# A change to a kernel

A Trainium2 kernel in raw Bass. Each change is traced through the code before it is run; then its result is given, and at the end why.

## The inputs

From the reference program:

~~~python
kernel_name = 'mk_prb_d1_jaxref_r8_8197c9'
_drawn_inputs = setup_inputs
def setup_inputs(seed: int=0):
    np.random.seed(seed)
    _w = jnp.asarray
    def _L0_attn_setup():
        import jax, jax.numpy as jnp
        import numpy as np
        D_MODEL = 256
        H = 16
        D_K = D_MODEL // H
        key = jax.random.key(seed)
        ks = jax.random.split(key, 9)
        b, n, d = (2, 256, D_MODEL)
        s = 1.0 / np.sqrt(d)
        return {'x': jax.random.normal(ks[0], (b, n, d), jnp.float32), 'Wq': jax.random.normal(ks[1], (d, d), jnp.float32) * s, 'bq': jax.random.normal(ks[2], (d,), jnp.float32) * 0.01, 'Wk': jax.random.normal(ks[3], (d, d), jnp.float32) * s, 'bk': jax.random.normal(ks[4], (d,), jnp.float32) * 0.01, 'Wv': jax.random.normal(ks[5], (d, d), jnp.float32) * s, 'bv': jax.random.normal(ks[6], (d,), jnp.float32) * 0.01, 'Wo': jax.random.normal(ks[7], (d, d), jnp.float32) * s, 'bo': jax.random.normal(ks[8], (d,), jnp.float32) * 0.01}
    _L0_attn_in = _L0_attn_setup()
    def _L0_ffn_setup():
        import jax, jax.numpy as jnp
        import numpy as np
        H = 256
        E = 16
        K = 4
        I = 176
        IS = 176 * 2
        B, S = (1, 128)
        key = jax.random.key(seed)
        ks = jax.random.split(key, 9)
        scale = 0.02
        return {'hidden_states': jax.random.normal(ks[0], (B, S, H), dtype=jnp.float32), 'gate_w': jax.random.normal(ks[1], (E, H), dtype=jnp.float32) * scale, 'w_gate': jax.random.normal(ks[2], (E, H, I), dtype=jnp.float32) * scale, 'w_up': jax.random.normal(ks[3], (E, H, I), dtype=jnp.float32) * scale, 'w_down': jax.random.normal(ks[4], (E, I, H), dtype=jnp.float32) * scale, 'sw_gate': jax.random.normal(ks[5], (H, IS), dtype=jnp.float32) * scale, 'sw_up': jax.random.normal(ks[6], (H, IS), dtype=jnp.float32) * scale, 'sw_down': jax.random.normal(ks[7], (IS, H), dtype=jnp.float32) * scale}
    _L0_ffn_in = _L0_ffn_setup()
    _d = {'L0_attn_x': _L0_attn_in['x'], 'L0_attn_Wq': _L0_attn_in['Wq'], 'L0_attn_bq': _L0_attn_in['bq'], 'L0_attn_Wk': _L0_attn_in['Wk'], 'L0_attn_bk': _L0_attn_in['bk'], 'L0_attn_Wv': _L0_attn_in['Wv'], 'L0_attn_bv': _L0_attn_in['bv'], 'L0_attn_Wo': _L0_attn_in['Wo'], 'L0_attn_bo': _L0_attn_in['bo'], 'L0_ffn_gate_w': _L0_ffn_in['gate_w'], 'L0_ffn_w_gate': _L0_ffn_in['w_gate'], 'L0_ffn_w_up': _L0_ffn_in['w_up'], 'L0_ffn_w_down': _L0_ffn_in['w_down'], 'L0_ffn_sw_gate': _L0_ffn_in['sw_gate'], 'L0_ffn_sw_up': _L0_ffn_in['sw_up'], 'L0_ffn_sw_down': _L0_ffn_in['sw_down']}
    _x0 = _d['L0_attn_x']
    _d['L0_attn_x'] = jax.random.normal(jax.random.fold_in(jax.random.key(seed), 1), (4, 1024, 256), dtype=_x0.dtype)
    del _x0
    return _d
def setup_inputs(seed=0):
    import zlib
    import numpy as np
    out = dict(_drawn_inputs(seed))
    spreads = {}
    factors = {'L0_attn_bq': 64.0,
     'L0_attn_bk': 64.0,
     'L0_attn_bv': 36.409,
     'L0_attn_bo': 39.848,
     'L0_ffn_gate_w': 8.0,
     'L0_ffn_w_gate': 8.0,
     'L0_ffn_w_up': 8.0,
     'L0_ffn_w_down': 7.998,
     'L0_ffn_sw_gate': 2.907,
     'L0_ffn_sw_up': 2.878,
     'L0_ffn_sw_down': 2.875,
     'L0_attn_Wq': 3.5,
     'L0_attn_Wk': 3.512,
     'L0_attn_Wv': 2.761}
    for name, (base, spread) in spreads.items():
        noise = np.random.default_rng([zlib.crc32(name.encode()), seed]).standard_normal(out[name].shape)
        drawn = base * np.exp(spread * noise) if base else spread * noise
        out[name] = jnp.asarray(drawn.astype(out[name].dtype))
    for name, factor in factors.items():
        out[name] = (out[name] * factor).astype(out[name].dtype)
    return out
~~~

## The kernel

This version passes the check below. Parts that the changes do not touch are left out, as marked.

~~~python
from contextlib import ExitStack
import concourse.bass as bass
from concourse import mybir
F32 = mybir.dt.float32
F16 = mybir.dt.float16
BF16 = mybir.dt.bfloat16
I32 = mybir.dt.int32
U32 = mybir.dt.uint32
ALU = mybir.AluOpType
ACT = mybir.ActivationFunctionType
AX = mybir.AxisListType
P = 128
XS = 64.0
WS = 256.0
HS = 8.0
PASSES = [(0, 0), (0, 1), (1, 0)]
# ... lines 17 to 23 left out
def token_mixer_with_experts(nc, x, wq, bq, wk, bk, wv, bv, wo, bo,
                             gate_w, w_gate, w_up, w_down, sw_gate, sw_up, sw_down, out):
    B, N, D = x.shape
    T = B * N
    E, _, I = w_gate.shape
    SH = sw_gate.shape[1] // I
    EW = E + SH
# ... lines 31 to 37 stand in the diff
    TPC = CH // P
    HG = H // 4
    NG = B * HG
    KT = N // P
    QC = N // CH
    UT = T * TOPK // P + E
    RS = UT * P
# ... lines 45 to 51 stand in the diff
    xcol_d = nc.dram_tensor("xcol_d", (TT, P, 4 * P), F16).ap()
    q_d = nc.dram_tensor("q_d", (B, HALVES, HG, 2, DK, 2, N), F16).ap()
    k_d = nc.dram_tensor("k_d", (B, HALVES, HG, 2, DK, 2, N), F16).ap()
    v_d = nc.dram_tensor("v_d", (B, HG, P, KT * VW), F32).ap()
    slot_d = nc.dram_tensor("slot_d", (RS, 2), I32).ap()
    acc_d = nc.dram_tensor("acc_d", (T + P, D), F32).ap()
    rsum_d = nc.dram_tensor("rsum_d", (2, 4, N), F32).ap()
    keep = ExitStack()
    with keep:
        def alloc(ctx):
            def sb(name, shape, dt=F32):
                return ctx.enter_context(nc.sbuf_tensor(name, shape, dt))
            def ps(name, shape, dt=F32):
                return ctx.enter_context(nc.psum_tensor(name, shape, dt))
            def sem(name):
                return ctx.enter_context(nc.semaphore(name))
            return sb, ps, sem
        sb, _, sem = alloc(keep)
        ident16 = sb("ident16", [P, P], F16)
# ... lines 71 to 77 stand in the diff
        logits = sb("logits", [P, TT, E])
        entry = sb("entry", [P, TT * TOPK, 2], I32)
        slot_i = sb("slot_i", [P, TT * TOPK], I32)
        tile_e = sb("tile_e", [1, UT], I32)
        Qs = sb("Qs", [P, NB, 2, N], F16)
        Ks = sb("Ks", [P, NB, 2, N], F16)
        Vs = sb("Vs", [P, NB, KT * VW + 2 * DK])
        qk_in = [sem(f"qk_in{i}") for i in range(NB)]
        v_in = [sem(f"v_in{i}") for i in range(NB)]
        s = Kernel()
        s.x, s.wq, s.bq, s.wk, s.bk, s.wv, s.bv, s.wo = x, wq, bq, wk, bk, wv, bv, wo
        s.bo, s.gate_w, s.w_gate, s.w_up, s.w_down, s.sw_gate, s.sw_up, s.sw_down = bo, gate_w, w_gate, w_up, w_down, sw_gate, sw_up, sw_down
        s.xf, s.out, s.xrow_d, s.xcol_d, s.q_d, s.k_d, s.v_d, s.slot_d = xf, out, xrow_d, xcol_d, q_d, k_d, v_d, slot_d
# ... lines 91 to 97 stand in the diff
        route(nc, s)
        attention_and_experts(nc, s)
class Kernel:
    pass
def wait_apart(eng, sem, value, passed):
    eng.wait_ge(sem, value)
    eng.sem_inc(passed, 1)
def load_keys_and_queries(sp, s, g):
    b, hg, buf = g // s.HG, g % s.HG, g % NB
    for e in range(2):
        for dst, src, blocks in ((s.Ks, s.k_d, ((0, 0), (1, 1), (2, 0))), (s.Qs, s.q_d, ((0, 0), (1, 0), (2, 1)))):
            for n, a in blocks:
                r = 64 * e + n * s.DK
                sp.dma_start(dst[r:r + s.DK, buf].rearrange("r j t -> r (j t)"),
                             src[b, a, hg, e].rearrange("r j t -> r (j t)")).then_inc(s.qk_in[buf], 16)
QK_LOADS = 12
def load_values(sp, s, g):
    b, hg, buf = g // s.HG, g % s.HG, g % NB
# ... lines 116 to 122 stand in the diff
    with ExitStack() as ctx:
        sb, ps, sem = s.alloc(ctx)
        w32 = sb("w32", [P, 3, HC, D])
        g32 = sb("g32", [E, D])
        w16 = sb("w16", [P, 3, 2, HC, D], F16)
        gT32 = sb("gT32", [P, HC, E])
        g16 = sb("g16", [P, 2, HC, E], F16)
# ... lines 130 to 136 stand in the diff
        XT = sb("XT", [P, 2, TPC, 2, HC, P], F16)
        st6 = sb("st6", [P, TPC, 6])
        mv = sb("mv", [P, TPC, 2])
# ... lines 140 to 145 left out
        F2 = sb("F2", [P, 4, HALVES, CH], F16)
        V = sb("V", [P, HG * TPC * 4, DK + 1])
        Vg = V[:, :, :].rearrange("p (g j h) e -> p g j h e", g=HG, j=TPC)
        tp = [ps(f"tp{i}", [P, 2, 4 * P], F16) for i in range(2)]
        qk = [ps(f"qk{i}", [P, CH]) for i in range(2)]
        vp = [ps(f"vp{i}", [P, 2, D]) for i in range(2)]
        lg = ps("lg", [P, TPC, E])
        gt = ps("gt", [P, HC, E])
        sp_passed = sem("sp_passed"); dve_passed = sem("dve_passed")
        const_set = sem("const_set"); const_made = sem("const_made"); wo_clear = sem("wo_clear"); wo_in = sem("wo_in")
        gu_in = [sem(f"gu_in{i}") for i in range(EPC)]; hi_made = sem("hi_made"); lo_made = sem("lo_made")
        w_in = sem("w_in"); w_scaled = sem("w_scaled"); b_in = sem("b_in"); w_hi = sem("w_hi"); w_lo = sem("w_lo"); v_ones = sem("v_ones"); k_ones = sem("k_ones"); half_made = sem("half_made"); b_scaled = sem("b_scaled")
        gt_done = sem("gt_done"); gt_out = sem("gt_out")
        x_in = [sem("x_in0"), sem("x_in1")]
        stats = sem("stats"); aggr = sem("aggr"); ve_done = sem("ve_done"); rv_done = sem("rv_done")
        rstd_done = sem("rstd_done"); nw_done = sem("nw_done"); xn_done = sem("xn_done"); xhi = sem("xhi"); xlo = sem("xlo")
        turned = sem("turned"); xt_done = sem("xt_done")
        qk_done = sem("qk_done"); f1_done = sem("f1_done"); f2_done = sem("f2_done"); v_done = sem("v_done"); v_out = sem("v_out")
        lg_done = sem("lg_done"); lg_out = sem("lg_out")
        xr_st = sem("xr_st"); xt_st = sem("xt_st"); qk_st = [sem(f"qk_st{i}") for i in range(4)]; v_st = sem("v_st")
# ... lines 166 to 179 left out
        def _(sp):
# ... lines 181 to 189 left out
            sp.dma_start(bvb[:, :], s.bv.rearrange("(a n) -> a n", a=1).broadcast_to([P, D])).then_inc(b_in, 16)
            sp.wait_ge(wo_clear, 1)
            for hg in range(HG):
                for h in range(4):
                    r = (4 * hg + h) * DK
                    sp.dma_start(s.woP[32 * h:32 * h + DK, hg, :], s.wo[r:r + DK, :]).then_inc(wo_in, 16)
            sp.dma_start(s.woP[DK:DK + 1, 0, :], s.bo.rearrange("(a n) -> a n", a=1)).then_inc(wo_in, 16)
# ... lines 197 to 200 left out
            def step(c, p, first, last):
# ... lines 202 to 204 left out
                for i in range(4):
# ... lines 206 to 208 left out
                    sp.dma_start(dst[bass.ds(b, 1), :, 2 * m:2 * m + 2, :, :, :, p * CH:(p + 1) * CH]
# ... lines 210 to 212 left out
                wait_apart(sp, v_out, 2 * HG * (c + 1), sp_passed)
                b = c // 2 if isinstance(c, int) else (c - p) // 2
                w = TPC * s.VW
                sp.dma_start(s.v_d[bass.ds(b, 1), :, :, p * w:(p + 1) * w].rearrange("o g p x -> p (o g) x"),
                             V[:, :, :].rearrange("p (g x) e -> p g (x e)", g=HG)).then_inc(v_st, 16)
            store_rows(0, 0)
            over_steps(sp, step)
            sp.wait_ge(wo_in, 16 * (4 * HG + 1))
            sp.wait_ge(xr_st, 16 * NCH)
            sp.wait_ge(xt_st, 16 * NCH)
            for i in range(4):
                sp.wait_ge(qk_st[i], 16 * NCH)
            sp.wait_ge(v_st, 16 * NCH)
        @block.gpsimd
        def _(pool):
            def load_x(p, src):
                pool.dma_start(X[:, p], src.rearrange("(j p) d -> p j d", p=P)).then_inc(x_in[p], 16)
# ... lines 230 to 243 stand in the diff
                last = pool.affine_select(out=t[:, :], in_=t[:, :], compare_op=ALU.not_equal, fill=1.0, base=0,
                                          pattern=[[-1, P]], channel_multiplier=1)
            last.then_inc(const_made, 1)
            for n in range(SH):
                c = slice(n * I, (n + 1) * I)
                load_expert(n, s.sw_gate[:, c], s.sw_up[:, c], s.sw_down[c, :])
            pool.memset(V[:, :, DK:DK + 1], 1.0).then_inc(v_ones, 1)
# ... lines 251 to 256 left out
            def halves(t, compare, fill, sign):
                for e in range(2):
                    part = t[64 * e:64 * e + 64]
                    pool.affine_select(out=part, in_=part, compare_op=compare, fill=fill, base=0,
# ... lines 261 to 267 left out
            pool.affine_select(out=s.keepk[:, :], in_=s.keepk[:, :], compare_op=ALU.is_ge, fill=0.0, base=0,
                               pattern=[[1, P]], channel_multiplier=-1).then_inc(const_made, 1)
            pool.wait_ge(const_made, 2)
            def step(c, p, first, last):
                if not last:
                    pool.wait_ge(xn_done, TPC * (c + 1))
# ... lines 274 to 280 stand in the diff
        def one(t):
            return t.rearrange("p o c n -> p (o c) n")
# ... lines 283 to 289 stand in the diff
                act.wait_ge(rv_done, c + 1)
                act.activation(rstd[:, :], rv[:, :], ACT.Sqrt, scale=XS * XS).then_inc(rstd_done, 1)
            def rows_high(c, p):
                for j in range(TPC):
# ... lines 294 to 296 left out
                    act.activation(XR[:, p, j, 0], XN[:, j], ACT.Copy).then_inc(xhi, 1)
            def columns(c, p):
                for j in range(TPC):
                    if j % 2 == 0:
                        act.wait_ge(turned, TPC * c + j + 2)
                    if j == 0 and not (isinstance(c, int) and c < 2):
                        act.wait_ge(xt_st, 16 * (c - 1))
                        act.wait_ge(v_done, 2 * (c - 1))
# ... lines 305 to 313 stand in the diff
                act.wait_ge(qk_done, 4 * c + i + 1)
                if i >= 2 or not (isinstance(c, int) and c == 0):
                    act.wait_ge(f2_done, 4 * c + i - 1)
                bias = bqk[:, i // 2, i % MO:i % MO + 1]
                act.activation(F[:, i % 2], qk[i % 2][:, :], ACT.Identity, scale=QS / (XS * WS), bias=bias)
                if not (isinstance(c, int) and c == 0):
                    act.wait_ge(qk_st[i], 16 * c)
                act.activation(F2[:, i, 0], qk[i % 2][:, :], ACT.Identity, scale=QS / (XS * WS),
                               bias=bias).then_inc(f1_done, 1)
            def step(c, p, first, last):
# ... lines 324 to 331 left out
                if more(p, last):
                    columns(c + 1, 1 - p)
                act.wait_ge(lg_done, c + 1)
                act.activation(s.logits[:, bass.ds(c * TPC, TPC), :], lg[:, :, :], ACT.Copy,
                               scale=1.0 / (XS * WS)).then_inc(lg_out, 1)
# ... lines 337 to 339 left out
            for i in range(2):
                for h in range(HC):
                    to = F[:, i, h * D:(h + 1) * D].rearrange("p (g e r j) -> p e g r j", g=HG, e=2, j=2)
                    of = w32[:, i, h].rearrange("p (g j e r) -> p e g r j", g=HG, e=2, j=2)
                    for e in range(2):
                        act.activation(to[:, e], of[:, e], ACT.Copy, scale=WS).then_inc(w_scaled, 1)
            for i in range(2):
                act.wait_ge(w_scaled, 2 * HC * (i + 1))
                act.activation(flat(w16[:, i, 0]), F[:, i], ACT.Copy).then_inc(w_hi, 1)
            act.activation(w16[:, 2, 0], w32[:, 2], ACT.Copy, scale=WS).then_inc(w_hi, 1)
            act.wait_ge(gt_out, 1)
            act.activation(g16[:, 0], gT32[:, :, :], ACT.Copy, scale=WS).then_inc(w_hi, 1)
# ... lines 352 to 358 left out
        def _(dve):
# ... lines 360 to 375 left out
            def normalise(c, p):
# ... lines 377 to 379 left out
                newton(c, 2, dve.tensor_scalar(nw[:, 2], nw[:, 1], -0.5 / (XS * XS), 1.5, ALU.mult, ALU.add))
                newton(c, 3, dve.tensor_tensor(rfin[:, :], rstd[:, :], nw[:, 2], ALU.mult))
                if not (isinstance(c, int) and c == 0):
                    dve.wait_ge(xlo, TPC * c)
                for j in range(TPC):
                    dve.tensor_scalar(XN[:, j], X[:, p, j], mv[:, j, 0:1], rfin[:, j:j + 1],
                                      ALU.subtract, ALU.mult).then_inc(xn_done, 1)
            def rows_low(c, p):
                for j in range(TPC):
                    dve.wait_ge(xhi, TPC * c + j + 1)
                    dve.tensor_tensor(XR[:, p, j, 1], XN[:, j], XR[:, p, j, 0], ALU.subtract).then_inc(xlo, 1)
            def low_half(c, i):
                dve.wait_ge(f1_done, 4 * c + i + 1)
                dve.tensor_tensor(F2[:, i, 1], F[:, i % 2], F2[:, i, 0], ALU.subtract).then_inc(f2_done, 1)
            def values(c, i):
# ... lines 395 to 397 left out
                for g in range(HG):
                    gc = slice(4 * g * DK, 4 * (g + 1) * DK)
                    dve.scalar_tensor_tensor(
                        out=Vg[:, g, 2 * i:2 * i + 2, :, 0:DK],
                        in0=vp[i][:, :, gc].rearrange("p j (h e) -> p j h e", h=4), scalar=1.0 / (XS * WS),
# ... lines 403 to 415 stand in the diff
                    variances(c + 1, 1 - p)
                low_half(c, 0)
                low_half(c, 1)
# ... lines 419 to 431 left out
            for i in range(2):
                dve.wait_ge(w_hi, i + 1)
                dve.tensor_tensor(flat(w16[:, i, 1]), F[:, i], flat(w16[:, i, 0]), ALU.subtract).then_inc(w_lo, 1)
            dve.wait_ge(w_hi, 3)
            dve.scalar_tensor_tensor(out=w16[:, 2, 1], in0=w32[:, 2], scalar=WS, in1=w16[:, 2, 0],
                                     op0=ALU.mult, op1=ALU.subtract).then_inc(w_lo, 1)
            dve.wait_ge(w_hi, 4)
            dve.scalar_tensor_tensor(out=g16[:, 1], in0=gT32[:, :, :], scalar=WS, in1=g16[:, 0],
                                     op0=ALU.mult, op1=ALU.subtract).then_inc(w_lo, 1)
            dve.wait_ge(b_in, 16 * (2 * HG + 2))
            dve.tensor_scalar(bqk[:, :, :], bqk[:, :, :], QS, None, ALU.mult).then_inc(b_scaled, 1)
# ... lines 443 to 448 left out
        def _(pe):
            def turn(c, p):
# ... lines 451 to 460 left out
            def step(c, p, first, last):
# ... lines 462 to 484 left out
                for i in range(2):
                    if began:
                        pe.wait_ge(v_out, 2 * HG * c)
# ... lines 488 to 495 left out
            pe.wait_ge(b_in, 16 * (2 * HG + 2))
# ... lines 497 to 503 left out
def route(nc, s):
    TT, E, TOPK, UT, RS = s.TT, s.E, s.TOPK, s.UT, s.RS
    with ExitStack() as ctx:
        sb, ps, sem = s.alloc(ctx)
# ... lines 508 to 550 left out
        const = sem("r_const"); step = sem("r_step"); expd = sem("r_exp"); mm = sem("r_mm")
        routed = sem("routed"); zeroed = sem("zeroed"); c0 = sem("r_c0")
# ... lines 553 to 556 left out
        def _(pool):
# ... lines 558 to 566 left out
            pool.iota(s.entry[:, :, 0], [[P, TT], [0, TOPK]], base=0, channel_multiplier=1).then_inc(c0, 1)
            pool.wait_ge(c0, 3)
            pool.dma_start(s.xrow_d[s.T:s.T + P, :], zrow[:, :]).then_inc(zeroed, 16)
# ... lines 570 to 575 left out
        def _(sp):
# ... lines 577 to 580 left out
        def _(act):
# ... lines 582 to 584 left out
        def _(pe):
# ... lines 586 to 594 left out
        def _(dve):
            done = [0]
            def then(ins):
                done[0] += 1
                ins.then_inc(step, 1)
                dve.wait_ge(step, done[0])
# ... lines 601 to 641 left out
            then(dve.tensor_tensor(base[:, :], tend[:, :], tiles_f[:, :], ALU.subtract))
            then(dve.tensor_scalar(base[:, :], base[:, :], float(P), None, ALU.mult))
# ... lines 644 to 646 left out
            then(dve.tensor_tensor(pk[:, :, :, :], place[:, :, :].rearrange("p (a t) e -> p a t e", a=1)
                                   .broadcast_to([P, TOPK, TT, E]), hot[:, :, :, :], ALU.mult))
# ... lines 649 to 653 left out
            then(dve.tensor_scalar(pt_f[:, :], pf, float(UT), None, ALU.mult))
            then(dve.scalar_tensor_tensor(out=slot_f[:, :], in0=hi_f[:, :], scalar=1.0 - P * UT, in1=pt_f[:, :],
                                          op0=ALU.mult, op1=ALU.add))
            then(dve.tensor_copy(s.slot_i[:, :], slot_f[:, :]))
            dve.wait_ge(mm, 5)
            dve.tensor_copy(s.tile_e[:, :], te_p[:, :, :].rearrange("p c t -> p (c t)")[:, 0:UT]).then_inc(routed, 1)
# ... lines 660 to 666 stand in the diff
        sb, ps, sem = s.alloc(ctx)
        PB = 3
        probs = sb("probs", [P, PB, 4 * CH])
        part = sb("part", [P, 2, 2, 2, 2, KT])
        rmax = sb("rmax", [P, 2, 4 * KT])
        nm = sb("nm", [4 * KT, 2, 2, P], F16)
        oe = sb("oe", [P, QC, CH])
        sums = sb("sums", [P, 4 * N // P])
        recs = sb("recs", [P, 4 * N // P])
        rb = sb("rb", [P, QC, CH])
        OT = sb("OT", [P, HG, N])
        YA = sb("YA", [P, KT, D])
        slots = sb("slots", [P, UT, 2], I32)
        GB, AHEAD = 8, 10
        XG = sb("XG", [P, GB, 2, HC, P], F16)
        XC = sb("XC", [P, 2, 2, HC, P], F16)
        xs = sb("xs", [P, 2, D])
# ... lines 684 to 691 stand in the diff
        smp = ps("smp", [P, 2, CH])
        stp = ps("stp", [P, 2, CH])
        pvp = ps("pvp", [P, CH])
        gup = ps("gup", [P, CH])
        turn = ps("turn", [P, CH])
# ... lines 697 to 703 stand in the diff
        last_tiles = [stp[:, 0, 0:D], stp[:, 1, 0:D], gup[:, 0:D], turn[:, 0:D]]
        SLOTS = 20
        ST = TT - KT
        SU = ST * SH
        NV = TT * SH + UT
# ... lines 709 to 721 left out
        STEPS = [(q, t, max(0, t * P - q * CH)) for q in range(QC) for t in range((q + 1) * CH // P)]
        NST = len(STEPS)
        DIAG = [st for st, (q, t, _) in enumerate(STEPS) if t * P >= q * CH]
        SCP = []
        for st, (_, _, q0) in enumerate(STEPS):
            SCP += [(st, (0, 1))] if CH - q0 <= CH // 2 else [(st, (0,)), (st, (1,))]
        assert len(SCP) == SLOTS and MP == TURN
        LAST = [max(n for n, x in enumerate(SCP) if x[0] == st) for st in range(NST)]
# ... lines 730 to 741 left out
        def fixed_work(g, n):
            st, pairs = SCP[n]
# ... lines 744 to 768 left out
        def half_after(b, h):
            last = (b + 1) * HG * SLOTS + PROJECT_FROM + h * KT + KT - 2
            return max(v - 1 - SU for v in range(SU + 1, SU + UT + 1) if second_slot[v] <= last)
        HALF_AFTER = {half_after(b, h): (b, h) for b in range(B - 1) for h in range(2)}
        assert len(HALF_AFTER) == 2 * (B - 1)
        assert second_slot[NV - KT // 2 * SH] < (NG - 1) * SLOTS + LAST_FROM
# ... lines 775 to 779 left out
        ALL_ADDS = (1 + UT // 2 + len(HALF_AFTER), UT // 2)
        a_const = sem("a_const")
        smax_done = sem("smax_done"); red_done = sem("red_done"); rmax_done = sem("rmax_done")
        mT_done = sem("mT_done"); nm_a = sem("nm_a"); nm_done = sem("nm_done"); nm_in = sem("nm_in")
        st_done = sem("st_done"); exp_done = sem("exp_done"); pv_done = sem("pv_done"); oe_done = sem("oe_done")
        sums_in = sem("sums_in"); rec_done = sem("rec_done"); rec_st = sem("rec_st"); rb_in = sem("rb_in")
        ot_done = sem("ot_done"); wo_done = sem("wo_done"); ya_done = sem("ya_done")
        scattered = sem("scattered"); sl_in = sem("sl_in")
        xg_in = [sem(f"xg_in{i}") for i in range(GB)]
        xc_in = [sem("xc_in0"), sem("xc_in1")]; xs_in = [sem("xs_in0"), sem("xs_in1")]
# ... lines 790 to 796 stand in the diff
        @block.gpsimd
        def _(pool):
# ... lines 799 to 804 stand in the diff
            pool.dma_start(s.out[T:T + P, :], YA[:, 0]).then_inc(added[0], 16)
            for i in range(TT * TOPK):
                pool.indirect_dma_start(s.slot_d, bass.IndirectOffsetOnAxis(ap=s.slot_i[:, i:i + 1], axis=0),
                                        s.entry[:, i, :], None).then_inc(scattered, 16)
            pool.wait_ge(scattered, 16 * TT * TOPK)
# ... lines 810 to 812 left out
            def gather(r):
# ... lines 814 to 816 left out
                pool.indirect_dma_start(XG[:, q].rearrange("p a c t -> p (a c t)"), None, s.xrow_d,
                                        bass.IndirectOffsetOnAxis(ap=slots[:, r, 0:1], axis=0)).then_inc(xg_in[q], 16)
            def scatter_add(r):
# ... lines 820 to 822 left out
                pool.indirect_dma_start((s.out, s.acc_d)[r % 2], bass.IndirectOffsetOnAxis(ap=slots[:, r, 0:1], axis=0),
# ... lines 824 to 856 left out
        def _(sp):
# ... lines 858 to 870 left out
            def spread_reciprocals(g):
# ... lines 872 to 874 left out
                for h in range(4):
                    sp.dma_start(rb[32 * h:32 * h + 32].rearrange("p q c -> p (q c)"),
                                 s.rsum_d[g % 2, h:h + 1, :].broadcast_to([32, N])).then_inc(rb_in, 16)
            def shared_columns(t):
                if t >= 2:
                    sp.wait_ge(gu_done, SH * (t - 1))
                sp.dma_start(XC[:, t % 2].rearrange("p a c t -> p (a c t)"), s.xcol_d[t]).then_inc(xc_in[t % 2], 16)
            def late_columns(t):
                sp.wait_ge(xp_done, UT - GB + t - ST + 1)
# ... lines 884 to 903 left out
            sp.wait_ge(a_const, 2)
            sp.dma_start(s.acc_d.rearrange("(t p) d -> p t d", p=P),
                         YA[:, 0:1].broadcast_to([P, TT + 1, D])).then_inc(cleared, 16)
            sp.dma_start(s.out[ST * P:T, :], s.xf[ST * P:T, :]).then_inc(cleared, 16)
# ... lines 908 to 935 left out
        def _(pe):
            def masks(banks, col, mask, halves):
                for a, begin, end in halves:
                    for e in range(2):
                        rows = slice(64 * e, 64 * e + 64)
# ... lines 941 to 943 left out
            def max_piece(g, m, banks, reduced):
# ... lines 945 to 952 left out
                for i, (t, k0, w, col) in enumerate(blocks):
                    for e in range(2):
                        rows = slice(64 * e, 64 * e + STK)
# ... lines 956 to 962 left out
            def turn_max(g):
                pe.wait_ge(rmax_done, g + 1)
                pe.transpose(mxp, rmax[:, g % 2, :], s.ident[:, :]).then_inc(mT_done, 1)
            def score_piece(g, n):
                st, pairs = SCP[n]
# ... lines 968 to 974 left out
                for i, j in enumerate(pairs):
                    for e in range(2):
                        rows = slice(64 * e, 64 * e + STM)
# ... lines 978 to 981 left out
            def values(g, st):
# ... lines 983 to 989 left out
                if st in DIAG:
                    pe.wait_ge(masked, len(DIAG) * g + DIAG.index(st) + 1)
                else:
                    pe.wait_ge(exp_done, SLOTS * g + LAST[st] + 1)
                for h in range(4):
                    o = t * VW + h * (DK + 1)
                    last = pe.matmul(pvp[32 * h:32 * h + 32, q0:CH], Vs[:, buf, o:o + 2 * DK],
                                     probs[:, st % PB, h * w:(h + 1) * w], start=t == 0,
                                     stop=t == (q + 1) * CH // P - 1, tile_position=(0, 32 * h))
                last.then_inc(pv_done, 1)
            def project_groups(bank, t, begin, end):
                for hg in range(begin, end):
                    last = pe.matmul(bank, OT[:, hg, t * P:(t + 1) * P], s.woP[:, hg, :],
                                     start=hg == 0, stop=hg == HG - 1)
                return last
            def project(b, t, youts):
                if t == 0:
                    pe.wait_ge(ot_done, QC * HG * (b + 1) - (1 if b == B - 1 else 0))
# ... lines 1008 to 1011 left out
                project_groups(wop if b < B - 1 else early, t, 0, HG).then_inc(wo_done, 1)
            def spread_sums(q):
                pe.wait_ge(inverted, q + 1)
                if q == 0:
                    pe.wait_ge(nm_done, NG)
                    pe.wait_ge(sel_made, 1)
# ... lines 1018 to 1027 stand in the diff
                q = r % GB
                pe.wait_ge(xg_in[q], 16 * (r // GB + 1))
                pe.wait_ge(hl_done, turned_h[0])
                if turned_rows[0]:
                    pe.wait_ge(xc_done, turned_rows[0])
                for a in range(2):
                    for h in range(HC):
                        o = (a * HC + h) * P
# ... lines 1036 to 1040 left out
            def expert_of(v):
                return experts[v - SU] if shared_of(v) is None else E + v % SH
            def gate_up(v):
                if v:
                    pe.wait_ge(hf_done, v)
                u = shared_of(v)
                if u is not None:
                    x = u // SH
                    if u % SH == 0:
# ... lines 1050 to 1053 left out
                    columns = XC[:, x % 2] if x < ST else XG[:, x - ST]
                else:
                    x = v - SU
                    pe.wait_ge(xc_done, x + 1)
                    columns = XC[:, x % 2]
                e = expert_of(v)
# ... lines 1060 to 1066 stand in the diff
            def turn_h(v):
                pe.wait_ge(hf_done, v + 1)
                if v:
                    pe.wait_ge(hl_done, v)
# ... lines 1071 to 1093 stand in the diff
            for m in range(MP):
                max_piece(0, m, (smp, stp)[m % 2], m - 1)
            turn_max(0)
# ... lines 1097 to 1099 left out
            for g in range(NG):
                for n in range(SLOTS):
# ... lines 1102 to 1107 left out
                    if a is not None and z is not None:
# ... lines 1109 to 1140 left out
            for i in range(KT // 2):
                project_groups(last_tiles[i], KT // 2 + i, HG - 1, HG).then_inc(wo_done, 1)
        @block.vector
        def _(dve):
# ... lines 1145 to 1150 left out
            def close_max(g):
                p = g % 2
                dve.wait_ge(red_done, MP * (g + 1))
                dve.tensor_tensor(rmax[:, p, :], part[:, p, 0].rearrange("p e j t -> p (e j t)"),
                                  part[:, p, 1].rearrange("p e j t -> p (e j t)"), ALU.max).then_inc(rmax_done, 1)
            def send_to_rows(g):
                p = g % 2
                dve.wait_ge(mT_done, g + 1)
                dve.tensor_scalar(nm[:, p, 0], mxp, -1.0 / ONES, None, ALU.mult).then_inc(nm_a, 1)
                dve.wait_ge(nm_a, g + 1)
                dve.scalar_tensor_tensor(out=nm[:, p, 1], in0=mxp, scalar=-1.0 / ONES, in1=nm[:, p, 0], op0=ALU.mult,
                                         op1=ALU.subtract).then_inc(nm_done, 1)
# ... lines 1163 to 1172 left out
            def normalise(g):
                b, hg = g // HG, g % HG
# ... lines 1175 to 1177 left out
                for q in range(QC):
                    dve.tensor_tensor(OT[:, hg, q * CH:(q + 1) * CH], rb[:, q], oe[:, q], ALU.mult).then_inc(ot_done, 1)
# ... lines 1180 to 1185 left out
            def normalise_last(q):
                dve.wait_ge(spread, q + 1)
                dve.wait_ge(oe_done, QC * (NG - 1) + q + 1)
                dve.tensor_tensor(OT[:, HG - 1, q * CH:(q + 1) * CH], smp[:, q, :], oe[:, q], ALU.mult).then_inc(ot_done, 1)
            def silu_times_up(v):
                dve.wait_ge(th_done, v + 1)
                dve.scalar_tensor_tensor(out=sg[:, :], in0=th[:, :], scalar=1.0, in1=gup[:, 0:I],
                                         op0=ALU.add, op1=ALU.mult).then_inc(sg_done, 1)
# ... lines 1194 to 1200 stand in the diff
                dve.tensor_tensor(h16[:, v % 2, 1].rearrange("i c t -> i (c t)"), hp,
                                  h16[:, v % 2, 0].rearrange("i c t -> i (c t)"), ALU.subtract).then_inc(hl_done, 1)
            def shared_out(t):
                if t >= ST:
                    dve.wait_ge(y_done, SH * (t + 1) + UT)
                    if (t - ST) % (KT // 2) == 0:
                        dve.wait_ge(added[0], 16 * (adds_before_half(B - 2, (t - ST) // (KT // 2)) + 1))
                    dve.tensor_scalar(YA[:, t - ST], yp, 1.0 / (HS * WS), None, ALU.mult).then_inc(yo_done, 1)
                    return
                dve.wait_ge(y_done, SH * (t + 1))
# ... lines 1211 to 1213 left out
                dve.scalar_tensor_tensor(out=Y[:, t % YB], in0=yp, scalar=1.0 / (HS * WS), in1=xs[:, t % 2],
                                         op0=ALU.mult, op1=ALU.add).then_inc(yo_done, 1)
# ... lines 1216 to 1224 left out
            def with_shared(t, bank):
                dve.wait_ge(yo_done, ST + UT + t + 1)
                dve.tensor_tensor(YA[:, t], bank, YA[:, t], ALU.add).then_inc(ya_done, 1)
            def mask_probs(g, st):
                w = CH - STEPS[st][2]
                block = probs[:, st % PB, 0:4 * w].rearrange("p (h w) -> p h w", h=4)[:, :, 0:P]
                dve.wait_ge(exp_done, SLOTS * g + LAST[st] + 1)
                dve.tensor_tensor(block, block, s.keepk[:, :].rearrange("p (h k) -> p h k", h=1).broadcast_to([P, 4, P]),
                                  ALU.min).then_inc(masked, 1)
            def after_second(v):
# ... lines 1235 to 1241 stand in the diff
            send_to_rows(0)
            for g in range(NG):
                for n in range(SLOTS):
                    a, z = FIRST.get((g, n)), SECOND.get((g, n))
                    if a is not None and z is not None:
# ... lines 1247 to 1250 left out
                        if n == TURN - 1:
                            close_max(g + 1)
                    if n == TURN and g + 1 < NG:
# ... lines 1254 to 1267 stand in the diff
                        normalise(g - 1)
                    if n == OUT0:
                        if g == NG - 1:
# ... lines 1271 to 1284 left out
        def _(act):
            def exps(g, n):
                st, pairs = SCP[n]
                w = CH - STEPS[st][2]
                act.wait_ge(st_done, SLOTS * g + n + 1)
                if n != LAST[st] or len(pairs) == 2:
                    if NST * g + st >= PB:
                        act.wait_ge(pv_done, NST * g + st - PB + 1)
                if len(pairs) == 2:
                    to = probs[:, st % PB, 0:4 * w].rearrange("p (j e w) -> p e j w", j=2, e=2)
                    of = stp[:, :, 0:2 * w].rearrange("p e (j w) -> p e j w", j=2)
                else:
                    j = pairs[0]
                    to = probs[:, st % PB, 2 * j * w:(2 * j + 2) * w].rearrange("p (e w) -> p e w", e=2)
                    of = stp[:, :, 0:w]
                act.activation(to, of, ACT.Exp, scale=float(DK) ** -0.5 / QS ** 2).then_inc(exp_done, 1)
            def gates(v):
                act.wait_ge(gu_done, v + 1)
                if v:
                    act.wait_ge(sg_done, v)
                act.activation(th[:, :], gup[:, 0:I], ACT.Tanh, scale=0.5 / (XS * WS)).then_inc(th_done, 1)
            def high_part(v):
                act.wait_ge(hT_done, v + 1)
# ... lines 1308 to 1313 stand in the diff
                act.activation(XC[:, r % 2].rearrange("p a c t -> p (a c t)"), xp, ACT.Copy).then_inc(xc_done, 1)
            def second_half(v):
                high_part(v)
                if v and shared_of(v - 1) is None:
                    routed_out(v - 1 - SU)
            def routed_out(r):
# ... lines 1320 to 1327 left out
                act.activation(Y[:, r % YB], yp, ACT.Copy, scale=weight).then_inc(yo_done, 1)
            for g in range(NG):
                for n in range(SLOTS):
                    a, z = FIRST.get((g, n)), SECOND.get((g, n))
# ... lines 1332 to 1343 stand in the diff
def kernel(**inputs):
    import numpy as _np
    import concourse.bacc as _bacc
# ... lines 1347 to 1360 left out
~~~

## The check

Each version is built for the chip and then run in the instruction-level simulator with its race detector on. The run must end, and the outputs must be finite and agree with the reference within bounds. A version can fail by a data race, a semaphore race, a deadlock, NaN or inf, wrong values, a read of memory that it has not written, or a refusal by the build. The simulator fills memory that was never written with NaN and refuses most reads of bytes that still belong to an earlier tile. The race detector takes semaphore waits and drains, with what follows from them, as order. Queue order serves between TensorE's matmuls and transposes, except in the row-tile case below; on another engine it does not order a compute instruction's write after an earlier compute instruction's read, whatever the distance. It also counts as data races, when nothing orders them, two engines on one PSUM bank and 32-partition quadrant, reads included; two matmuls from different row tiles of one tiling mode into one bank and quadrant; and two Pool instructions in which different Q7 cores both read or both write the same 16 partitions, the cores being counted from each operand's start partition. A wait on an engine's compute instruction covers its earlier compute instructions. Most reads of SBUF or PSUM bytes last written under another tensor's name are refused, padding included.

## Change 1, to the kernel above

~~~diff
--- before.py
+++ after.py
@@ -31,7 +31,7 @@
     H, DK = 16, D // 16
     TOPK = 4
     HC = D // P
-    IP = I // 2
+    IT = I - P
     TT = T // P
     CH = 512
     NCH = T // CH
@@ -45,7 +45,7 @@
     STK = TERMS * DK
     STM = STK + 2
     VW = 4 * (DK + 1)
-    assert D == 256 and N % CH == 0 and I % 2 == 0 and DK == 16
+    assert D == 256 and N % CH == 0 and 0 < IT <= 48 and DK == 16
     nc.disable_value_cache = True
     xf = x.rearrange("b n d -> (b n) d")
     xrow_d = nc.dram_tensor("xrow_d", (T + P, 2 * D), F16).ap()
@@ -71,7 +71,7 @@
         idh = sb("idh", [P, 2, P], BF16)
         ident = sb("ident", [P, P])
         gu_w = sb("gu_w", [P, EW, 2, HC, 2 * I], F16)
-        dn_w = sb("dn_w", [IP, EW, 2, 2, D], F16)
+        dn_w = sb("dn_w", [P, EW, 3, D], F16)
         woP = sb("woP", [P, HG, D])
         maskq = sb("maskq", [P, 2, P], BF16)
         keepk = sb("keepk", [P, P])
@@ -91,7 +91,7 @@
         s.rsum_d, s.alloc, s.ident16, s.idh, s.ident, s.gu_w, s.dn_w, s.woP = rsum_d, alloc, ident16, idh, ident, gu_w, dn_w, woP
         s.maskq, s.keepk, s.logits, s.entry, s.slot_i, s.tile_e, s.B, s.N = maskq, keepk, logits, entry, slot_i, tile_e, B, N
         s.D, s.T, s.E, s.I, s.SH, s.EW, s.H, s.DK = D, T, E, I, SH, EW, H, DK
-        s.TOPK, s.HC, s.IP, s.TT, s.CH, s.NCH, s.TPC, s.HG = TOPK, HC, IP, TT, CH, NCH, TPC, HG
+        s.TOPK, s.HC, s.IT, s.TT, s.CH, s.NCH, s.TPC, s.HG = TOPK, HC, IT, TT, CH, NCH, TPC, HG
         s.NG, s.KT, s.QC, s.UT, s.RS, s.STK, s.STM = NG, KT, QC, UT, RS, STK, STM
         s.VW, s.Qs, s.Ks, s.Vs, s.qk_in, s.v_in, s.acc_d = VW, Qs, Ks, Vs, qk_in, v_in, acc_d
         prepare(nc, s)
@@ -116,7 +116,7 @@
     sp.dma_start(s.Vs[:, buf, 0:s.KT * s.VW], s.v_d[b, hg]).then_inc(s.v_in[buf], 16)
 def prepare(nc, s):
     D, E, HC, H, DK, TT, TPC, CH, NCH = s.D, s.E, s.HC, s.H, s.DK, s.TT, s.TPC, s.CH, s.NCH
-    I, IP, HG, SH = s.I, s.IP, s.HG, s.SH
+    I, IT, HG, SH = s.I, s.IT, s.HG, s.SH
     MO = D // P
     EPC = E // NCH
     assert EPC == SH == 2 and NCH % 2 == 0 and NCH >= 6 and s.QC == 2 and s.HG == 2 * MO
@@ -130,7 +130,7 @@
         bqk = sb("bqk", [P, 2, MO])
         bvb = sb("bvb", [P, D])
         gu = sb("gu_stage", [P, EPC, HC, 2, I])
-        dn = sb("dn_stage", [IP, EPC, 2, D])
+        dn = sb("dn_stage", [P, EPC, 2, D])
         X = sb("X", [P, 2, TPC, D])
         XN = sb("XN", [P, TPC, D])
         XR = sb("XR", [P, 2, TPC, 2, D], F16)
@@ -230,14 +230,17 @@
             def load_expert(n, g, u, d):
                 pool.dma_start(gu[:, n, :, 0, :], g.rearrange("(c p) i -> p c i", p=P)).then_inc(gu_in[n], 16)
                 pool.dma_start(gu[:, n, :, 1, :], u.rearrange("(c p) i -> p c i", p=P)).then_inc(gu_in[n], 16)
-                pool.dma_start(dn[:, n], d.rearrange("(c p) n -> p c n", p=IP)).then_inc(gu_in[n], 16)
+                pool.dma_start(dn[:, n, 0], d[0:P, :]).then_inc(gu_in[n], 16)
+                for r in (0, P // 2):
+                    pool.dma_start(dn[r:r + IT, n, 1], d[P:I, :]).then_inc(gu_in[n], 16)
             for p in range(2):
                 load_x(p, s.xf[p * CH:(p + 1) * CH, :])
             for t in (s.ident16, s.ident):
                 pool.memset(t[:, :], 0.0)
             for t in (s.idh, s.maskq):
                 pool.memset(t[:, :, :], 0.0)
-            last = pool.memset(s.keepk[:, :], 3.0e38)
+            pool.memset(s.keepk[:, :], 3.0e38)
+            last = pool.memset(dn[:, :, 1], 0.0)
             last.then_inc(const_set, 1)
             pool.wait_ge(const_set, 1)
             for t in (s.ident16, s.ident):
@@ -274,7 +277,7 @@
                     load_x(p, s.xf[bass.ds((c + 2) * CH, CH), :])
                 for n in range(EPC):
                     e = c * EPC + n
-                    pool.wait_ge(lo_made, 2 * (c * EPC + n + 1))
+                    pool.wait_ge(lo_made, 3 * (c * EPC + n + 1))
                     load_expert(n, *(w[bass.ds(e, 1)].rearrange("o r c -> (o r) c") for w in (s.w_gate, s.w_up, s.w_down)))
             over_steps(pool, step)
             pool.wait_ge(k_ones, 1)
@@ -283,7 +286,7 @@
         def expert_parts(c, n):
             e = slice(E + n, E + n + 1) if c is None else bass.ds(c * EPC + n, 1)
             return ([one(s.gu_w[:, e, a]).rearrange("p c (a i) -> p c a i", a=2) for a in range(2)],
-                    [one(s.dn_w[:, e, a]) for a in range(2)])
+                    [one(s.dn_w[:, e, 0:3:2])] + [one(s.dn_w[:, e, a:a + 1]) for a in range(3)])
         @block.scalar
         def _(act):
             def root(c):
@@ -305,9 +308,9 @@
                     act.activation(XT[:, p, j].rearrange("p a c t -> p (a c t)"), tp[j // 2][:, j % 2],
                                    ACT.Copy).then_inc(xt_done, 1)
             def weights_high(c, n):
-                (gh, _), (dh, _) = expert_parts(c, n)
+                (gh, _), (dh, *_) = expert_parts(c, n)
                 done = 0 if c is None else c + 1
-                act.wait_ge(gu_in[n], 48 * (done + 1))
+                act.wait_ge(gu_in[n], 80 * (done + 1))
                 act.activation(gh, gu[:, n], ACT.Copy, scale=WS).then_inc(hi_made, 1)
                 act.activation(dh, dn[:, n], ACT.Copy, scale=WS).then_inc(hi_made, 1)
             def product(c, i):
@@ -403,13 +406,16 @@
                         in1=bvb[:, gc].rearrange("p (j h e) -> p j h e", j=1, h=4).broadcast_to([P, 2, 4, DK]),
                         op0=ALU.mult, op1=ALU.add).then_inc(v_out, 1)
             def weights_low(c, n):
-                (gh, gl), (dh, dl) = expert_parts(c, n)
+                (gh, gl), (_, dh, dl, tl) = expert_parts(c, n)
                 done = n if c is None else SH + c * EPC + n
                 dve.wait_ge(hi_made, 2 * done + 1)
                 dve.scalar_tensor_tensor(out=gl, in0=gu[:, n], scalar=WS, in1=gh,
                                          op0=ALU.mult, op1=ALU.subtract).then_inc(lo_made, 1)
                 dve.wait_ge(hi_made, 2 * done + 2)
-                dve.scalar_tensor_tensor(out=dl, in0=dn[:, n], scalar=WS, in1=dh,
+                dve.scalar_tensor_tensor(out=dl, in0=dn[:, n, 0:1], scalar=WS, in1=dh,
+                                         op0=ALU.mult, op1=ALU.subtract).then_inc(lo_made, 1)
+                dve.scalar_tensor_tensor(out=tl[P // 2:P // 2 + IT], in0=dn[P // 2:P // 2 + IT, n, 1:2], scalar=WS,
+                                         in1=tl[P // 2:P // 2 + IT],
                                          op0=ALU.mult, op1=ALU.subtract).then_inc(lo_made, 1)
             def step(c, p, first, last):
                 if more(p, last):
@@ -660,7 +666,7 @@
 def attention_and_experts(nc, s):
     D, N, B, H, DK, HG, NG, KT, QC, CH, TT = s.D, s.N, s.B, s.H, s.DK, s.HG, s.NG, s.KT, s.QC, s.CH, s.TT
     STK, STM, VW = s.STK, s.STM, s.VW
-    E, SH, I, IP, HC, UT, TOPK, T = s.E, s.SH, s.I, s.IP, s.HC, s.UT, s.TOPK, s.T
+    E, SH, I, IT, HC, UT, TOPK, T = s.E, s.SH, s.I, s.IT, s.HC, s.UT, s.TOPK, s.T
     Qs, Ks, Vs, qk_in, v_in = s.Qs, s.Ks, s.Vs, s.qk_in, s.v_in
     assert N == 2 * CH and HG == 4 and QC == 2
     with ExitStack() as ctx:
@@ -684,8 +690,8 @@
         th = sb("th", [P, I])
         sg = sb("sg", [P, I])
         FB = 3
-        hf = sb("hf", [P, FB, I])
-        h16 = sb("h16", [IP, 2, 2, 2, P], F16)
+        hf = sb("hf", [P, FB, 2 * P])
+        h16 = sb("h16", [P, 2, 2, 2, P], F16)
         sel = sb("sel", [P, P])
         YB = 4
         Y = sb("Y", [P, YB, D])
@@ -697,7 +703,7 @@
         outs = ps("outs", [P, 2, D])
         mxp = smp[0:4 * KT, 0, 0:P]
         xp = turn[:, 0:2 * P].bitcast(F16)
-        hp = turn[0:IP, 2 * P:4 * P]
+        hp = turn[:, 2 * P:4 * P]
         yp = outs[:, 0]
         wop = outs[:, 1]
         early = smp[:, 1, 0:D]
@@ -790,7 +796,7 @@
         sel_made = sem("sel_made"); floored = sem("floored"); inverted = sem("inverted"); spread = sem("spread")
         late_in = [sem(f"late_in{i}") for i in range(GB)]
         xp_done = sem("xp_done"); xc_done = sem("xc_done"); gu_done = sem("gu_done"); th_done = sem("th_done")
-        sg_done = sem("sg_done"); hf_done = sem("hf_done"); hT_done = sem("hT_done"); hh_done = sem("hh_done"); hl_done = sem("hl_done")
+        sg_done = sem("sg_done"); hf_done = sem("hf_done"); hT_done = sem("hT_done"); hh_done = sem("hh_done"); hl_done = sem("hl_done"); hd_done = sem("hd_done")
         y_done = sem("y_done"); yo_done = sem("yo_done"); added = [sem("added0"), sem("added1")]; merged = sem("merged"); cleared = sem("cleared"); masked = sem("masked")
         out_st = [sem(f"out_st{i}") for i in range(YB)]
         block = ctx.enter_context(nc.Block())
@@ -799,6 +805,7 @@
             pool.memset(part[:, :, 1], -3.0e38).then_inc(a_const, 1)
             pool.memset(YA[:, 0], 0.0).then_inc(a_const, 1)
             pool.memset(sel[:, :], 0.0).then_inc(a_const, 1)
+            pool.memset(hf[:, :, I:], 0.0).then_inc(a_const, 1)
             pool.wait_ge(a_const, 3)
             pool.affine_select(out=sel[:, :], in_=sel[:, :], compare_op=ALU.not_equal, fill=1.0, base=-DK,
                                pattern=[[-32, 4], [0, 32]], channel_multiplier=1).then_inc(sel_made, 1)
@@ -1018,10 +1025,11 @@
                 else:
                     pe.wait_ge(ya_done, TT - KT // 2)
                 pe.matmul(smp[:, q, :], sel[:, :], rb[:, q], start=True, stop=True).then_inc(spread, 1)
-            def weights_of(t, e, *ix):
+            def weights_of(t, e, rows, *ix):
                 if isinstance(e, int):
-                    return t[(slice(None), e) + ix]
-                return t[(slice(None), bass.ds(e, 1)) + ix].rearrange("p o i -> p (o i)")
+                    return t[(slice(0, rows), e) + ix]
+                return t[(slice(0, rows), bass.ds(e, 1)) + ix].rearrange("p o i -> p (o i)")
+            DOWN = ((0, 0, P, 0), (0, 0, P, 1), (1, 0, P, 0), (0, 1, P // 2 + IT, 2), (1, 1, IT, 2))
             experts = {}
             turned_rows, turned_h = [0], [0]
             def turn_rows(r):
@@ -1060,7 +1068,7 @@
                 n = 0
                 for a, b in PASSES:
                     for h in range(HC):
-                        last = pe.matmul(gup[:, 0:2 * I], columns[:, a, h], weights_of(s.gu_w, e, b, h, slice(0, 2 * I)),
+                        last = pe.matmul(gup[:, 0:2 * I], columns[:, a, h], weights_of(s.gu_w, e, P, b, h, slice(0, 2 * I)),
                                          start=n == 0, stop=n == 5)
                         n += 1
                 last.then_inc(gu_done, 1)
@@ -1071,23 +1079,23 @@
                 if turned_rows[0]:
                     pe.wait_ge(xc_done, turned_rows[0])
                 for c in range(2):
-                    last = pe.transpose(hp[:, c * P:(c + 1) * P], hf[:, v % FB, c * IP:(c + 1) * IP], s.ident[:, :])
+                    last = pe.transpose(hp[:, c * P:(c + 1) * P], hf[:, v % FB, c * P:(c + 1) * P], s.ident[:, :])
                 last.then_inc(hT_done, 1)
                 turned_h[0] += 1
             def down(v, projected):
                 begin, end = (True, True) if shared_of(v) is None else (v % SH == 0, v % SH == SH - 1)
                 pe.wait_ge(hl_done, v + 1)
+                pe.wait_ge(hd_done, v + 1)
                 if begin and v:
                     pe.wait_ge(yo_done, outs_before(v))
                 if projected:
                     pe.wait_ge(ya_done, projected)
                 e = expert_of(v)
                 n = 0
-                for c in range(2):
-                    for a, b in PASSES:
-                        last = pe.matmul(yp, h16[:, v % 2, a, c], weights_of(s.dn_w, e, b, c, slice(0, D)),
-                                         start=begin and n == 0, stop=end and n == 5)
-                        n += 1
+                for a, c, rows, part in DOWN:
+                    last = pe.matmul(yp, h16[0:rows, v % 2, a, c], weights_of(s.dn_w, e, rows, part, slice(0, D)),
+                                     start=begin and n == 0, stop=end and n == len(DOWN) - 1)
+                    n += 1
                 last.then_inc(y_done, 1)
                 if shared_of(v) is None:
                     del experts[v - SU]
@@ -1194,7 +1202,7 @@
                 dve.wait_ge(sg_done, v + 1)
                 if v >= FB:
                     dve.wait_ge(hT_done, v - FB + 1)
-                dve.scalar_tensor_tensor(out=hf[:, v % FB], in0=sg[:, :], scalar=0.5 * HS / (XS * WS) ** 2,
+                dve.scalar_tensor_tensor(out=hf[:, v % FB, 0:I], in0=sg[:, :], scalar=0.5 * HS / (XS * WS) ** 2,
                                          in1=gup[:, I:2 * I], op0=ALU.mult, op1=ALU.mult).then_inc(hf_done, 1)
             def low_part(v):
                 dve.wait_ge(hh_done, v + 1)
@@ -1235,7 +1243,7 @@
                 u = shared_of(v - 1) if v else None
                 if u is not None and u % SH == SH - 1:
                     shared_out(u // SH)
-            dve.wait_ge(a_const, 1)
+            dve.wait_ge(a_const, 4)
             for m in range(MP):
                 reduce_piece(0, m, (smp, stp)[m % 2])
             close_max(0)
@@ -1254,14 +1262,14 @@
                         send_to_rows(g + 1)
                     if project_at(g, n) is not None:
                         attention_out(*project_at(g, n))
+                    for st in DIAG:
+                        if LAST[st] == n:
+                            mask_probs(g, st)
                     if a is not None:
                         silu_times_up(a)
                     elif z is not None:
                         low_part(z)
                         after_second(z)
-                    for st in DIAG:
-                        if LAST[st] == n:
-                            mask_probs(g, st)
                     if n == RECIPS and g:
                         reciprocals(g - 1)
                     if n == FINISH and g:
@@ -1308,6 +1316,9 @@
                 if v >= 2:
                     act.wait_ge(y_done, v - 1)
                 act.activation(h16[:, v % 2, 0].rearrange("i c t -> i (c t)"), hp, ACT.Copy).then_inc(hh_done, 1)
+            def tail_again(v):
+                act.wait_ge(hl_done, v + 1)
+                act.activation(h16[P // 2:P // 2 + IT, v % 2, 0, 1], h16[0:IT, v % 2, 0, 1], ACT.Copy).then_inc(hd_done, 1)
             def columns(r):
                 act.wait_ge(xp_done, r + 1)
                 act.wait_ge(gu_done, SU + r - 1)
@@ -1332,12 +1343,15 @@
                     if a is not None and z is not None:
                         second_half(z)
                     exps(g, n)
+                    if a is not None and z is not None:
+                        tail_again(z)
                     if a is not None:
                         if SU <= a + 1 < SU + UT:
                             columns(a + 1 - SU)
                         gates(a)
                     elif z is not None:
                         second_half(z)
+                        tail_again(z)
 _INS = ["L0_attn_x", "L0_attn_Wq", "L0_attn_bq", "L0_attn_Wk", "L0_attn_bk", "L0_attn_Wv", "L0_attn_bv",
         "L0_attn_Wo", "L0_attn_bo", "L0_ffn_gate_w", "L0_ffn_w_gate", "L0_ffn_w_up", "L0_ffn_w_down",
         "L0_ffn_sw_gate", "L0_ffn_sw_up", "L0_ffn_sw_down"]
~~~

### Trace

1. Hunks in order.
 - Setup: `IP` becomes `IT = I - P` = 176 - 128 = 48, with an assert; `dn_w` becomes `[P, EW, 3, D]`.
 - Staging: `dn` gets 128 rows; `load_expert` issues five DMAs instead of three; Pool zeroes `dn[:, :, 1]` under `const_set`.
 - Counts: `lo_made` goes from 2 to 3 per expert, the `gu_in` wait from 48 to 80.
 - `weights_high` and `weights_low`: new parts of `dn_w`.
 - Phase two: `hf` `[P, FB, 256]`, `h16` with 128 rows, `hp` on 128 partitions, semaphore `hd_done`, a fourth `a_const`.
 - PE: `weights_of` takes `rows`; `turn_h` turns full 128-column blocks; `down` runs five matmuls from `DOWN`.
 - DVE: zero-padded `hf`, wait `a_const` 4, `mask_probs` moved ahead of the gate work.
 - ACT: `tail_again` added in two places.

2. Is every staged byte written before it is read? `dn[:, n, 0]` gets 128 rows by DMA. `dn[:, n, 1]` is zeroed whole, then rows 0..47 and 64..111 both receive `d[P:I, :]`, 48 rows. Rows 48..63 and 112..127 stay zero. The memset carries `const_set`, and `pool.wait_ge(const_set, 1)` precedes the first `load_expert`, so the DMAs follow the memset. The earlier `keepk` memset is covered by that same later increment.

3. Do the counts agree? Gate, up, main down and two tails make 5 × 16 = 80. The shared load waits for 80 and step c for 80(c + 2), with `done = c + 1`. For reuse, loading (c, n) needs the consumption with index c·EPC + n, because EPC = SH = 2. That index completes at 3(c·EPC + n + 1): 3 for c = 0, n = 0; 6 for n = 1; 21 for c = 3, n = 0. The Pool wait uses exactly this, and the third increment comes after both DVE reads of `dn` and, through `hi_made`, after the ACT reads.

4. Which parts does each name mean? `expert_parts` returns [0:3:2], then 0, 1, 2. ACT writes `dh` = parts 0 and 2 from `dn[:, n]`, both `[P, 2, D]`; o has size 1, so grouping (o c) needs only the step of c. DVE unpacks `(_, dh, dl, tl)` as parts 0, 1, 2. Part 1 becomes the low half of rows 0..127. The tail instruction rewrites rows 64..111 of part 2 as scaled `dn` minus the high half already there. Output and `in1` are identical patterns, and both SBUF inputs start at partition 64, the same quadrant, so the two-quadrant hang described by the Trainium skill (VectorE: DVE Perf Modes) does not arise. The wait `2 * done + 2` orders ACT's write before this one. Final part 2: rows 0..47 high, 48..63 zero, 64..111 low.

5. Space: `dn_w` falls from 2048 to 1536 bytes per expert and partition, and `hf` grows by 3 × 80 × 4 = 960 bytes; the sum shrinks.

6. Are the padded columns of `hf` defined for the transpose? Pool writes 176..255 as its fourth `a_const` increment. DVE waits for 4 before any `hf_done`, and `turn_h` waits for `hf_done`, so PE is ordered behind the memset transitively. DVE writes only `0:I`, disjoint from Pool's bytes. Pool's own wait for 3 still covers `sel`, its third memset; all increments come from one engine in order.

7. Does the larger `hp` open a bank conflict? It now reaches quadrant 3 of `turn`. `xp` already lies on all four quadrants of that bank, and the accesses of `hp` keep their chain: `hT_done`, `hh_done`, `hl_done`, then the next turn waits for `hl_done`. Quadrants 0 to 2 needed every one of those orders beforehand, so quadrant 3 inherits them. For c = 1 the transpose yields the tail in rows 0..47 and zeros in 48..127.

8. Follow `h16` for v = 0, 1, 2. ACT writes high, DVE writes low from `hp` and high, then `tail_again` waits for `hl_done` v + 1 and copies rows 0..47 of (0, c = 1) to 64..111. That wait orders it after ACT's own `hh_done` write and after DVE's read of the target rows. For v = 2 `high_part` waits for `y_done` 1, so `down(0)` has finished with slot 0; `low_part` and `tail_again` follow through the chain. The copy moves from partition 0 to 64, 48 rows, SBUF to SBUF in F16; it fits from partition 64 to the end.

9. Does `DOWN` give the old sum? Main: high·high, high·low, low·high. Tail with K = 112: rows 0..47 high·high, 48..63 zero·zero, 64..111 high·low. Tail with K = 48: low·high. Nothing is missing, and `stop` falls at n = 4. K = 48 may take a smaller row tile, at row 0; printed writers of `outs` otherwise use K of 112 or 128, so two row tiles of one mode do not meet there. `down` waits for both `hl_done` and `hd_done`. The `weights_of` shapes are `[rows, 1, D]` for a dynamic expert, and the `gu_w` call passes `P`.

10. Can the new wait close a cycle? Each z reaches `tail_again` once, in either branch. In the z-only branch `high_part` already stood after `exps(g, n)`, so PE's dependence on it is old. In the joint branch `hd_done` now stands behind `exps`, which needs `st_done` for slot n and an older `pv_done`. A cycle would need `down(z)` issued before `score_piece(g, n)`. PE's slot order is left out, so this cannot be closed from the text, but nothing printed puts `down` first. `gates(a)` now sits behind `tail_again`, which needs `low_part(z)`; DVE's joint-branch lines are left out, while the printed `silu_times_up(a)` comes afterwards.

11. Does moving `mask_probs` stall anything? It waits for `exps` of this slot. ACT runs those before `gates(a)` and, in z-only slots, before `second_half(z)`, both of which the following DVE work already needed. So the mask waits for nothing later than what DVE was bound to wait for.

12. Weighing: data, counts and order hold wherever printed. The riskiest new access is ACT's rewrite of `h16[64:112, v % 2, 0, 1]`, closed by `act.wait_ge(hl_done, v + 1)` before it and `pe.wait_ge(hd_done, v + 1)` after it. The remaining doubt is a deadlock through the unseen PE slot order. The forecast is that the version passes.

Verdict before the run: it passes the check (chance of passing: 81 in 100).

### Result

The version passed the check. It also gave the right result on a Trainium2 chip.

## Why change 1 passed

A near version failed with a data race:

~~~text
PsumBankConflict: PSUM bank conflict (core 0): Activation READ(turn) and the earlier DVE READ(turn) both use PSUM bank 6, partitions 0-31, and nothing orders them: the earlier instruction is DVE instruction #482 and engine Activation is only synchronized with DVE instructions through #476.
Prior Instruction I-28997 : DVE TensorTensor wait:S[hh_done]>=1 out=[dt.float16@h16_set+256:[[1024, 128], [1, 256]]] in=[dt.float32@turn_set+256:[[512, 128], [1, 256]], dt.float16@h16_set:[[1024, 128], [1, 256]]] op=AluOpType.subtract  update:S[hl_done]++1
[cut]
~~~

From that version to this one:

~~~diff
--- before.py
+++ after.py
@@ -1317,6 +1317,7 @@
                     act.wait_ge(y_done, v - 1)
                 act.activation(h16[:, v % 2, 0].rearrange("i c t -> i (c t)"), hp, ACT.Copy).then_inc(hh_done, 1)
-                act.wait_ge(hh_done, v + 1)
-                act.activation(h16[P // 2:P // 2 + IT, v % 2, 0, 1], hp[0:IT, P:2 * P], ACT.Copy).then_inc(hd_done, 1)
+            def tail_again(v):
+                act.wait_ge(hl_done, v + 1)
+                act.activation(h16[P // 2:P // 2 + IT, v % 2, 0, 1], h16[0:IT, v % 2, 0, 1], ACT.Copy).then_inc(hd_done, 1)
             def columns(r):
                 act.wait_ge(xp_done, r + 1)
@@ -1343,4 +1344,6 @@
                         second_half(z)
                     exps(g, n)
+                    if a is not None and z is not None:
+                        tail_again(z)
                     if a is not None:
                         if SU <= a + 1 < SU + UT:
@@ -1349,4 +1352,5 @@
                     elif z is not None:
                         second_half(z)
+                        tail_again(z)
 _INS = ["L0_attn_x", "L0_attn_Wq", "L0_attn_bq", "L0_attn_Wk", "L0_attn_bk", "L0_attn_Wv", "L0_attn_bv",
         "L0_attn_Wo", "L0_attn_bo", "L0_ffn_gate_w", "L0_ffn_w_gate", "L0_ffn_w_up", "L0_ffn_w_down",
~~~

The weakest place is the extra ACT copy that puts the tail's high half into rows 64..111 of `h16`. Its data begins in `hp`, which lies in the bank of `turn`, and DVE's `low_part` reads `hp` as soon as `hh_done` rises.

In the near version the copy read `hp[0:IT, P:2 * P]` after `act.wait_ge(hh_done, v + 1)`. That wait covers only ACT's own first copy, and DVE's subtract waits for the same semaphore, so both engines could read `turn` together. The message names that subtract (DVE #482, `wait:S[hh_done]>=1`, `update:S[hl_done]++1`) and an Activation READ of `turn`, bank 6, partitions 0-31. The ACT instruction is not printed. ACT's first copy of `hp` is ordered before the subtract by `hh_done`, and its other reads of `turn` are kept apart from it by the waits for `hl_done` and `xc_done` in `turn_h` and `turn_rows`, so this second copy is the one left.

Here `tail_again` first executes `act.wait_ge(hl_done, v + 1)`, the subtract's own increment, and takes its source from `h16[0:IT, v % 2, 0, 1]` in SBUF. The copy no longer touches `turn`. The same wait orders its write after DVE's read of rows 64..111 of the high half, and `pe.wait_ge(hd_done, v + 1)` holds `down` until the copy is complete.

The rule is in the message and in the Trainium skill's PSUM page: two engines on one bank and quadrant must be ordered, two reads included. The skill reports that on trn2 such colliding reads raise an error and mostly return wrong data.

The trace in hindsight. The forecast was right. Step 8 decided it: the `hl_done` wait puts the copy after DVE's read, and the copy runs "SBUF to SBUF". Step 7 had checked the ordering on the bank of `turn`. The recounts hold: 80 for `gu_in`, 3, 6 and 21 for `lo_made`, 960 bytes for `hf`, five matmuls in `DOWN`. Step 10 rested on left-out lines, PE's slot order and DVE's joint branch; the passing run settles that no deadlock follows. The doubt in step 9 about the row tile for K = 48 is settled for this kernel by the check and by the right result on the chip.

To carry over. When an added copy on one engine re-reads a PSUM tile that another engine also reads, check for a wait on the other reader's completion, since a wait on the copying engine's own earlier instruction does not separate two readers of one bank and quadrant. Taking the data from an SBUF copy, after a wait that also covers the reader of the bytes being overwritten, removes that conflict.
